# A change to a kernel

A Trainium2 kernel in raw Bass. Each change is traced through the code before it is run; then its result is given, and at the end why.

## The inputs

From the reference program:

~~~python
kernel_name = 'mk_conv_seq_d4_conv_nchw256_r4_36d872'
~~~

The reference program's inputs, by name, type and shape:

~~~text
x: float32 [4, 64, 16, 16]
L0_conv_Wq: float32 [32, 64]
L0_conv_bq: float32 [32]
L0_conv_Wk: float32 [32, 64]
L0_conv_bk: float32 [32]
L0_conv_Wv: float32 [64, 64]
L0_conv_bv: float32 [64]
L1_conv_Wf: float32 [8, 64]
L1_conv_bf: float32 [8]
L1_conv_Wg: float32 [8, 64]
L1_conv_bg: float32 [8]
L1_conv_Wh: float32 [64, 64]
L1_conv_bh: float32 [64]
L1_conv_gamma: float32 [1]
L2_conv_Wq: float32 [64, 64]
L2_conv_Wk: float32 [64, 64]
L2_conv_Wv: float32 [64, 64]
L2_conv_gamma: float32 [1]
L3_conv_gn_w: float32 [64]
L3_conv_gn_b: float32 [64]
L3_conv_qkv_w: float32 [192, 64]
L3_conv_qkv_b: float32 [192]
L3_conv_proj_w: float32 [64, 64]
L3_conv_proj_b: float32 [64]
L3_conv_gproj_w: float32 [64, 64]
L3_conv_gproj_b: float32 [64]
~~~

## The kernel

This version passes the check below.

~~~python
from contextlib import ExitStack
import numpy as np
import concourse.bass as bass
from concourse import mybir
B, C, N = 4, 64, 256
PAIRS = 2
P = 128
HALF = N // 2
HID0 = 32
HID1 = 8
HEADS, HD = 8, 8
GROUP = 2
KINDS3 = 3
Q_LOW = (2, 3)
K_LOW = (1, 3)
QUAD = 32
MAXROW = KINDS3 * HD
HPG = P // QUAD
EPS = 1e-5
VALUES0 = 4
GROUPS = [
    [("w0", P), ("cols", 16)],
    [("ident", P), ("w1", P), ("wv1", P), ("vb1", P)],
    [("nq2", P), ("nk2", P), ("wv2", P), ("gavg", P)],
    [("wq3", P), ("wk3", P), ("wv3", P), ("wg3", P), ("wp3", P)],
    [("wv0", P)],
]
COLS = ["b0", "b1", "bv0", "gamma1", "gamma2", "bq3", "bk3", "ones_rows",
        "gn_w", "gn_b", "proj_b", "gproj_b", "minus_ones_rows", "bv3"]
def places():
    at, where, spans = 0, {}, []
    for group in GROUPS:
        first = at
        for name, width in group:
            where[name] = (at, width)
            at += width
        spans.append((first, at))
    return where, spans, at
def conv_attention_chain(nc: bass.Bass, x: bass.AP, pack: bass.AP, out: bass.AP):
    f32, f32r = mybir.dt.float32, mybir.dt.float32r
    ALU, ACT, AX = mybir.AluOpType, mybir.ActivationFunctionType, mybir.AxisListType
    where, spans, width = places()
    x_pairs = x.rearrange("(p b) c h w -> p (b c) (h w)", p=PAIRS)
    out_pairs = out.rearrange("(p b) c h w -> p (b c) (h w)", p=PAIRS)
    R = range(PAIRS)
    UNITS = 4 * PAIRS
    with ExitStack() as ctx:
        def sb(name, shape, dt=f32):
            return ctx.enter_context(nc.sbuf_tensor(name, shape, dt))
        def pair_sb(name, shape, dt=f32):
            return [sb(f"{name}{p}", shape, dt) for p in R]
        def pair_sem(name):
            return [ctx.enter_context(nc.semaphore(f"{name}{p}")) for p in R]
        W = sb("W", [P, width])
        def w(name):
            a, n = where[name]
            return W[:, a:a + n]
        def col(name):
            a = where["cols"][0] + COLS.index(name)
            return W[:, a:a + 1]
        ident = w("ident")
        ident_r = sb("ident_r", [P, P], f32r)
        idle = sb("idle", [P, N], f32r)
        one_rows = sb("one_rows", [P, P])
        feature_bias = sb("feature_bias", [P, 2])
        X = pair_sb("X", [P, N])
        Qs = pair_sb("Q", [P, N])
        K0s = pair_sb("K0", [2 * HID0, N])
        A2 = sb("A2", [P, P])
        V = pair_sb("V", [P, 2, P])
        VS = pair_sb("VS", [P, 2, P])
        NM = [[sb(f"NM{p}{b}", [P, 2]) for b in range(2)] for p in R]
        SUM = pair_sb("SUM", [P, 2, 2])
        RS = pair_sb("RS", [P, 2, 2])
        RB = pair_sb("RB", [P, N])
        ATT = pair_sb("ATT", [P, N])
        E = [[sb(f"E{p}{b}", [P, 2, N]) for b in range(2)] for p in R]
        ET = [[sb(f"ET{p}{b}", [P, 2, N]) for b in range(2)] for p in R]
        ST6 = pair_sb("ST6", [P, 6])
        MV = pair_sb("MV", [P, 2])
        GM = pair_sb("GM", [P, 8])
        half_pow = sb("half_pow", [P, 1])
        XN = pair_sb("XN", [P, N])
        QH, QL = pair_sb("QH", [P, N], f32r), pair_sb("QL", [P, N], f32r)
        KH, KL = pair_sb("KH", [P, N], f32r), pair_sb("KL", [P, N], f32r)
        sel = {k: sb(f"sel_{k}", [P, 2, HEADS, QUAD], f32r) for k in ("qh", "ql", "kh", "kl")}
        QKS = [sb(f"QKS{i}", [P, 2, N], f32r) for i in range(4)]
        QSA = [sb(f"QSA{i}", [P, N], f32r) for i in range(2)]
        NM3 = [sb(f"NM3{i}", [P, 2, HPG]) for i in range(2)]
        AUGW = [sb(f"AUGW{i}", [P, 2, P], f32r) for i in range(2)]
        E3 = [sb(f"E3{i}", [P, HPG, 2, N]) for i in range(2)]
        VA = pair_sb("VA", [P, 2, 2, HEADS, QUAD])
        OS = [sb(f"OS{i}", [P, 2, N]) for i in range(2)]
        R3 = [sb(f"R3{i}", [P, 4, HPG]) for i in range(2)]
        ON = pair_sb("ON", [P, 2, 2, C])
        OT = pair_sb("OT", [P, N])
        Y = pair_sb("Y", [P, N])
        PS = [ctx.enter_context(nc.psum_tensor(f"PS{p}", [P, 2048], f32)) for p in R]
        bank_a = [PS[p][:, 0:512] for p in R]
        bank_b = [PS[p][:, 512:1024] for p in R]
        bank_c = [PS[p][:, 1024:1536] for p in R]
        bank_d = [PS[p][:, 1536:2048] for p in R]
        s_low, s_high = PS[0][:, 0:1024], PS[1][:, 1024:2048]
        t_banks, mix_bank, turn_bank = PS[1][:, 0:1024], bank_c[0], bank_a[0]
        stack_bank = bank_d[0]
        t_late = PS[1][:, 1024:2048]
        k3_banks = [bank_b[0][:, 0:N], bank_c[1][:, 0:N]]
        q3_banks = [bank_a[0][:, 0:N], mix_bank[:, 0:N]]
        v3_banks = [bank_c[0][:, 0:N], bank_d[1][:, N:2 * N]]
        turn_late, back_late, spare_late = bank_b[1], bank_c[1], bank_d[1]
        x_loaded = pair_sem("x_loaded")
        w_loaded = [ctx.enter_context(nc.semaphore(f"w_loaded{g}")) for g in range(len(GROUPS))]
        prep_vector = ctx.enter_context(nc.semaphore("prep_vector"))
        ones_set = ctx.enter_context(nc.semaphore("ones_set"))
        idle_set = ctx.enter_context(nc.semaphore("idle_set"))
        prep_pool = ctx.enter_context(nc.semaphore("prep_pool"))
        q_made, k_made, v_made = pair_sem("q_made"), pair_sem("k_made"), pair_sem("v_made")
        q_out, k_out, v_out = pair_sem("q_out"), pair_sem("k_out"), pair_sem("v_out")
        a2_made = ctx.enter_context(nc.semaphore("a2_made"))
        a2_out = ctx.enter_context(nc.semaphore("a2_out"))
        scores = pair_sem("scores")
        maxima = pair_sem("maxima")
        exps = pair_sem("exps")
        recips = pair_sem("recips")
        rows_made, rows_out = pair_sem("rows_made"), pair_sem("rows_out")
        attended = pair_sem("attended")
        turned = pair_sem("turned")
        turned_out = pair_sem("turned_out")
        turned_out1 = pair_sem("turned_out1")
        mixed = pair_sem("mixed")
        x_new = pair_sem("x_new")
        stat = pair_sem("stat")
        group_mean, rstd, xn_out, gfeat_made = (pair_sem(n) for n in
                                                ("group_mean", "rstd", "xn_out", "gfeat_made"))
        q_high, q_low, k_high, k_low = (pair_sem(n) for n in ("q_high", "q_low", "k_high", "k_low"))
        stacked, stack_out, scores3, maxima3, max_high, max_parts = (
            ctx.enter_context(nc.semaphore(n)) for n in
            ("stacked", "stack_out", "scores3", "maxima3", "max_high", "max_parts"))
        aug_made, aug_out, scores_t, exps3, mixed3 = (
            ctx.enter_context(nc.semaphore(n)) for n in
            ("aug_made", "aug_out", "scores_t", "exps3", "mixed3"))
        o_out, o_out_v, turned3, recips3, on_out = (
            ctx.enter_context(nc.semaphore(n))
            for n in ("o_out", "o_out_v", "turned3", "recips3", "on_out"))
        out_bias_made = ctx.enter_context(nc.semaphore("out_bias_made"))
        back_made, ot_out, proj_made = (
            ctx.enter_context(nc.semaphore(n)) for n in ("back_made", "ot_out", "proj_made"))
        y_out, stored = pair_sem("y_out"), pair_sem("stored")
        def rows_of_maxima(u):
            return AUGW[u % 2][:, :, :].rearrange("q h (j r) -> q h j r", r=QUAD)
        def t_of(u, two):
            return t_late if two == 1 and u >= 6 else t_banks
        def mix_of(u):
            if u == 6:
                return bank_b[0][:, 0:N]
            if u == 7:
                return bank_a[1][:, 0:N]
            return mix_bank[:, u % 2 * N:(u % 2 + 1) * N]
        def score_banks(u, two):
            if u == 0 and two == 1:
                return t_banks
            return s_low if two == 0 or u < 2 else s_high
        block = ctx.enter_context(nc.Block())
        @block.sync
        def _(sp):
            for p in R:
                sp.dma_start(X[p][:, :], x_pairs[p]).then_inc(x_loaded[p], 16)
            for g, (a, z) in enumerate(spans):
                if g not in (0, VALUES0):
                    sp.dma_start(W[:, a:z], pack[:, a:z]).then_inc(w_loaded[g], 16)
            for p in R:
                sp.wait_ge(y_out[p], 1)
                sp.dma_start(out_pairs[p], Y[p][:, :]).then_inc(stored[p], 16)
            for p in R:
                sp.wait_ge(stored[p], 16)
        ZEROED = 2 * PAIRS + len(sel) + 1
        PREPARED = ZEROED + PAIRS + 1 + 2 * KINDS3
        @block.gpsimd
        def _(pool):
            pool.memset(one_rows[:, :], 1.0).then_inc(ones_set, 1)
            for p in R:
                pool.memset(AUGW[p][:, :, :].bitcast(f32), 0.0).then_inc(prep_pool, 1)
                pool.memset(VA[p][:, :, :, :, :], 0.0).then_inc(prep_pool, 1)
            for k in sel:
                pool.memset(sel[k][:, :, :, :].bitcast(f32), 0.0).then_inc(prep_pool, 1)
            pool.memset(half_pow[:, :], -0.5).then_inc(prep_pool, 1)
            pool.wait_ge(prep_pool, ZEROED)
            for p in R:
                pool.memset(VA[p].rearrange("t h b e r -> t (h b e) r")[:, :, HD:HD + 1], 1.0)\
                    .then_inc(prep_pool, 1)
            pool.wait_ge(w_loaded[1], 16)
            pool.tensor_copy(ident_r[:, :], ident).then_inc(prep_pool, 1)
            fold = ident.rearrange("p (b h d) -> p b h d", b=2, d=HD)
            for side, low in (("q", Q_LOW), ("k", K_LOW)):
                for kind in range(KINDS3):
                    part = side + ("l" if kind in low else "h")
                    pool.tensor_copy(sel[part][:, :, :, kind * HD:(kind + 1) * HD], fold)\
                        .then_inc(prep_pool, 1)
            def group_rstd(p):
                pool.wait_ge(stat[p], 5)
                pool.tensor_tensor(GM[p][:, 3:4], GM[p][:, 2:3], half_pow[:, :], ALU.pow)\
                    .then_inc(rstd[p], 1)
            def parts_of_maxima(u):
                rows, maxima_u = rows_of_maxima(u), NM3[u % 2][:, :, :]
                pool.wait_ge(maxima3, 2 * u + 2)
                if u >= 2:
                    pool.wait_ge(aug_made, u - 1)
                pool.tensor_copy(rows[:, :, :, MAXROW], maxima_u).then_inc(max_high, 1)
                pool.wait_ge(max_high, u + 1)
                pool.tensor_tensor(rows[:, :, :, MAXROW + 1], maxima_u,
                                   rows[:, :, :, MAXROW].bitcast(f32), ALU.subtract)\
                    .then_inc(max_parts, 1)
            group_rstd(0)
            group_rstd(1)
            parts_of_maxima(0)
            for u in range(1, UNITS):
                parts_of_maxima(u)
        @block.tensor
        def _(pe):
            def keep_clock(n, bank):
                for _ in range(n):
                    pe.matmul(bank[:, 0:N], idle[:, 0:P], idle[:, :], start=True, stop=True)
            def halves(t, rows, half):
                return t[rows, half * HALF:(half + 1) * HALF]
            def values(layer, tokens, p):
                if layer == 0:
                    pe.wait_ge(w_loaded[VALUES0], 16)
                bank = v3_banks[p] if layer == 3 else bank_c[p][:, 0:N]
                if layer == 3 and p == 1:
                    pe.wait_ge(stat[1], 10)
                for half in range(2):
                    mm = pe.matmul(bank[:, half * P:(half + 1) * P],
                                   tokens[:, half * HALF:(half + 1) * HALF], w(f"wv{layer}"),
                                   start=True, stop=True)
                mm.then_inc(v_made[p], 1)
            def values1(p):
                if p == 0:
                    pe.wait_ge(ones_set, 1)
                for half in range(2):
                    to = bank_c[p][:, N + half * P:N + (half + 1) * P]
                    pe.matmul(to, one_rows[:, :], w("vb1"), start=True, stop=False)
                    mm = pe.matmul(to, X[p][:, half * HALF:(half + 1) * HALF], w("wv1"),
                                   start=False, stop=True)
                mm.then_inc(v_made[p], 1)
            def spread_reciprocals(layer, p):
                pe.wait_ge(recips[p], layer + 1)
                if layer == 0 and p == 1:
                    pe.wait_ge(rows_out[0], 1)
                elif layer == 2:
                    pe.wait_ge(rows_out[1 - p], 1 + p)
                for half in range(2):
                    at = p * N + half * HALF
                    for b in range(2):
                        mm = pe.matmul(bank_d[1][b * C:(b + 1) * C, at:at + HALF],
                                       RS[p][:, b, half:half + 1].broadcast_to([P, C]),
                                       ident, start=True, stop=True)
                mm.then_inc(rows_made[p], 1)
            def project(layer, p):
                if layer == 0:
                    pe.wait_ge(x_loaded[p], 16)
                    if p == 0:
                        pe.wait_ge(w_loaded[0], 16)
                else:
                    if p == 0:
                        pe.wait_ge(w_loaded[layer], 16)
                    pe.wait_ge(x_new[p], layer)
                if layer == 2 and p == 0:
                    pe.wait_ge(a2_out, 1)
                lhs = A2[:, :] if layer == 2 else w(f"w{layer}")
                pe.matmul(bank_a[p][:, 0:N], lhs, X[p][:, :], start=True, stop=True)\
                    .then_inc(q_made[p], 1)
            def query_key_product():
                pe.wait_ge(w_loaded[2], 16)
                pe.matmul(bank_d[0][:, 0:P], w("nq2"), w("nk2"), start=True, stop=True)\
                    .then_inc(a2_made, 1)
            def out_bias_product():
                pe.wait_ge(w_loaded[3], 16)
                pe.matmul(bank_d[0][:, P:P + 1], w("wp3"), col("bv3"), start=True,
                          stop=True).then_inc(out_bias_made, 1)
            def score(layer, p):
                pe.wait_ge(q_out[p], layer + 1)
                if layer < 2:
                    pe.wait_ge(k_out[p], layer + 1)
                lhs = Qs[p]
                rhs = X[p] if layer == 2 else K0s[p]
                size = C if layer == 2 else QUAD
                for half in range(2):
                    for b in range(2):
                        rows = slice(b * size, (b + 1) * size)
                        bank = (bank_a, bank_b)[b][p]
                        mm = pe.matmul(bank[:, half * N:(half + 1) * N], halves(lhs, rows, half),
                                       rhs[rows, :], start=True, stop=True)
                        if half == 1:
                            mm.then_inc(scores[p], 1)
            def turn(layer, b, p):
                bank = (bank_a, bank_b)[b][p]
                pe.wait_ge(exps[p], 2 * layer + b + 1)
                if layer == 0 and p == 0 and b == 0:
                    pe.wait_ge(w_loaded[1], 16)
                for m in range(2):
                    for n in range(2):
                        tp = pe.transpose(bank[:, m * N + n * HALF:m * N + (n + 1) * HALF],
                                          E[p][b][:, n, m * HALF:(m + 1) * HALF], ident)
                tp.then_inc(turned[p], 1)
            def mix(layer, p):
                pe.wait_ge(v_out[p], layer + 1)
                if layer != 1:
                    pe.wait_ge(turned_out[p], layer // 2 + 1)
                    pe.wait_ge(turned_out1[p], layer // 2 + 1)
                lhs, rhs = (VS[p], E[p]) if layer == 1 else (V[p], ET[p])
                for m in range(2):
                    for b in range(2):
                        mm = pe.matmul(bank_c[p][b * C:(b + 1) * C, 0:N],
                                       lhs[:, m, b * C:(b + 1) * C], rhs[b][:, m, :],
                                       start=(m == 0), stop=(m == 1))
                mm.then_inc(mixed[p], 1)
            def group_means(p):
                pe.wait_ge(stat[p], 2)
                pe.matmul(bank_d[p][:, 0:2], w("gavg"), MV[p][:, :], start=True, stop=True)\
                    .then_inc(group_mean[p], 1)
            def project3(p):
                if p == 0:
                    pe.wait_ge(w_loaded[3], 16)
                pe.wait_ge(stat[p], 8)
                pe.matmul(bank_d[p][:, 0:1], w("wg3"), GM[p][:, 6:7], start=True, stop=True)\
                    .then_inc(gfeat_made[p], 1)
                pe.wait_ge(xn_out[p], 1)
                pe.matmul(k3_banks[p], w("wk3"), XN[p][:, :], start=True, stop=True)\
                    .then_inc(k_made[p], 1)
                if p == 1:
                    pe.wait_ge(v_out[0], 4)
                pe.matmul(q3_banks[p], w("wq3"), XN[p][:, :], start=True, stop=True)\
                    .then_inc(q_made[p], 1)
            def stack(u):
                p, b, g = u // 4, u // 2 % 2, u % 2
                if u == 0:
                    pe.wait_ge(prep_pool, PREPARED)
                elif u < 3:
                    pe.wait_ge(stack_out, u)
                else:
                    pe.wait_ge(aug_out, u - 2)
                    if u == 3:
                        keep_clock(2, stack_bank)
                for i, side, hi, lo, high, low in ((1, "k", KH, KL, k_high, k_low),
                                                   (0, "q", QH, QL, q_high, q_low)):
                    if u % 4 == 0:
                        pe.wait_ge(high[p], 1)
                        pe.wait_ge(low[p], 1)
                    for part, t in (("h", hi), ("l", lo)):
                        lhs = sel[side + part][:, b, g * HPG:(g + 1) * HPG, :]
                        mm = pe.matmul(stack_bank[:, i * N:(i + 1) * N],
                                       lhs.rearrange("c h r -> c (h r)"), t[p][:, :],
                                       start=(part == "h"), stop=(part == "l"))
                mm.then_inc(stacked, 1)
            def score3(u, two):
                pe.wait_ge(stack_out, u + 1)
                if u == 2 and two == 1:
                    pe.wait_ge(k_low[1], 1)
                    pe.wait_ge(v_out[1], 4)
                elif u in (1, 2):
                    pe.wait_ge(maxima3, 2 * u - 1 + 2 * two if u == 1 else 4)
                elif u > 2:
                    pe.wait_ge(maxima3, 2 * u - 1 + two)
                bank = score_banks(u, two)
                for half in range(2):
                    for j in (2 * two, 2 * two + 1):
                        rows = slice(j * QUAD, j * QUAD + MAXROW)
                        at = (j % 2) * 2 * N + half * N
                        mm = pe.matmul(bank[:, at:at + N],
                                       QKS[u % 4][rows, 0, half * HALF:(half + 1) * HALF],
                                       QKS[u % 4][rows, 1, :], start=True, stop=True)
                mm.then_inc(scores3, 1)
            def max_rows(u):
                pe.wait_ge(max_parts, u + 1)
                if u + 2 < UNITS:
                    pe.wait_ge(stack_out, u + 3)
                else:
                    pe.wait_ge(aug_out, u)
                    pe.wait_ge(on_out, 1)
                for half in range(2):
                    mm = pe.matmul(stack_bank[:, half * HALF:(half + 1) * HALF],
                                   AUGW[u % 2][:, half, :], ident_r[:, :], start=True, stop=True)
                mm.then_inc(aug_made, 1)
            def score_t(u, two):
                pe.wait_ge(aug_out, u + 1)
                if u == 0 and two == 0:
                    pe.wait_ge(turned_out[1], 2)
                    pe.wait_ge(turned_out1[1], 2)
                elif u == 6 and two == 1:
                    pe.wait_ge(maxima3, 2 * UNITS)
                elif u == 7:
                    pe.wait_ge(exps3, 13 + two)
                else:
                    pe.wait_ge(exps3, 2 * u + two)
                for m in range(2):
                    for j in (2 * two, 2 * two + 1):
                        rows = slice(j * QUAD, (j + 1) * QUAD)
                        at = (j % 2) * 2 * N + m * N
                        mm = pe.matmul(t_of(u, two)[:, at:at + N],
                                       QKS[u % 4][rows, 1, m * HALF:(m + 1) * HALF],
                                       QSA[u % 2][rows, :], start=True, stop=True)
                mm.then_inc(scores_t, 1)
            def mix3(u):
                p, b, g = u // 4, u // 2 % 2, u % 2
                pe.wait_ge(exps3, 2 * u + 2)
                pe.wait_ge(v_out[p], 4)
                if u == 0:
                    pe.wait_ge(q_low[1], 1)
                if u in (2, 4):
                    pe.wait_ge(o_out, u // 2)
                if u == 6:
                    pe.wait_ge(maxima3, 2 * UNITS - 1)
                for m in range(2):
                    for j in range(HPG):
                        mm = pe.matmul(mix_of(u)[j * QUAD:(j + 1) * QUAD, :],
                                       VA[p][:, m, b, g * HPG + j, :], E3[u % 2][:, j, m, :],
                                       start=(m == 0), stop=(m == 1))
                mm.then_inc(mixed3, 1)
            def turn3(batch, groups, n):
                if n in (3, 4):
                    pe.wait_ge(o_out_v, n - 2)
                else:
                    pe.wait_ge(o_out, (1, 2, 3)[n // 2])
                if n in (2, 3, 5):
                    pe.wait_ge(on_out, n - 1)
                if n == 1:
                    pe.wait_ge(aug_out, 6)
                if n == 2:
                    pe.wait_ge(maxima3, 2 * UNITS - 1)
                if n == 4:
                    pe.wait_ge(exps3, 15)
                bank = (stack_bank, turn_bank, turn_bank, turn_late)[batch]
                for g in groups:
                    for half in range(2):
                        at = (2 * g + half) * P
                        tp = pe.transpose(bank[:, at:at + P],
                                          OS[batch % 2][:, g, half * HALF:(half + 1) * HALF], ident)
                tp.then_inc(turned3, 1)
            def back3(p):
                pe.wait_ge(on_out, (2, 5)[p])
                pe.wait_ge(aug_out, UNITS)
                bank = (stack_bank, back_late)[p]
                if p == 1:
                    pe.wait_ge(exps3, 2 * UNITS)
                for half in range(2):
                    tp = pe.transpose(bank[:, half * HALF:(half + 1) * HALF],
                                      ON[p][:, half, :, :].rearrange("q b c -> q (b c)"), ident)
                tp.then_inc(back_made, 1)
            def out3(p):
                pe.wait_ge(ot_out, p + 1)
                bank = (stack_bank, back_late)[p]
                pe.matmul(bank[:, 0:N], w("wp3"), OT[p][:, :], start=True, stop=True)\
                    .then_inc(proj_made, 1)
            pe.wait_ge(idle_set, 1)
            keep_clock(9, bank_d[0])
            project(0, 0)
            keep_clock(3, bank_d[0])
            project(0, 1)
            score(0, 0)
            score(0, 1)
            values(0, X[0], 0)
            values(0, X[1], 1)
            keep_clock(3, bank_d[0])
            turn(0, 0, 0)
            turn(0, 1, 0)
            spread_reciprocals(0, 0)
            mix(0, 0)
            query_key_product()
            turn(0, 0, 1)
            project(1, 0)
            turn(0, 1, 1)
            score(1, 0)
            spread_reciprocals(0, 1)
            mix(0, 1)
            values1(0)
            project(1, 1)
            values1(1)
            score(1, 1)
            mix(1, 0)
            project(2, 0)
            score(2, 0)
            values(2, X[0], 0)
            out_bias_product()
            mix(1, 1)
            turn(2, 0, 0)
            project(2, 1)
            turn(2, 1, 0)
            score(2, 1)
            spread_reciprocals(2, 0)
            mix(2, 0)
            keep_clock(4, bank_b[0])
            turn(2, 0, 1)
            values(2, X[1], 1)
            group_means(0)
            turn(2, 1, 1)
            spread_reciprocals(2, 1)
            keep_clock(6, bank_b[0])
            project3(0)
            mix(2, 1)
            stack(0)
            values(3, XN[0], 0)
            score3(0, 0)
            score3(0, 1)
            stack(1)
            group_means(1)
            keep_clock(4, bank_c[1])
            score3(1, 0)
            stack(2)
            keep_clock(6, bank_c[1])
            max_rows(0)
            keep_clock(4, bank_c[1])
            score_t(0, 0)
            project3(1)
            score3(1, 1)
            score_t(0, 1)
            values(3, XN[1], 1)
            stack(3)
            score3(2, 0)
            max_rows(1)
            pe.wait_ge(q_low[1], 1)
            keep_clock(4, mix_bank)
            score_t(1, 0)
            score3(2, 1)
            stack(4)
            keep_clock(2, mix_bank)
            score_t(1, 1)
            score3(3, 0)
            mix3(0)
            max_rows(2)
            score3(3, 1)
            score_t(2, 0)
            stack(5)
            score3(4, 0)
            score3(4, 1)
            score_t(2, 1)
            max_rows(3)
            mix3(1)
            score_t(3, 0)
            stack(6)
            score3(5, 0)
            score3(5, 1)
            score_t(3, 1)
            max_rows(4)
            mix3(2)
            score_t(4, 0)
            stack(7)
            score3(6, 0)
            score3(6, 1)
            score_t(4, 1)
            max_rows(5)
            mix3(3)
            score_t(5, 0)
            turn3(0, (0, 1), 1)
            score3(7, 0)
            score3(7, 1)
            score_t(5, 1)
            max_rows(6)
            mix3(4)
            score_t(6, 0)
            mix3(5)
            score_t(6, 1)
            max_rows(7)
            turn3(1, (0, 1), 2)
            score_t(7, 0)
            score_t(7, 1)
            mix3(6)
            turn3(2, (0, 1), 3)
            turn3(3, (0,), 4)
            mix3(7)
            back3(0)
            pe.wait_ge(exps3, 2 * UNITS)
            keep_clock(1, spare_late)
            turn3(3, (1,), 5)
            out3(0)
            keep_clock(2, spare_late)
            back3(1)
            keep_clock(3, spare_late)
            out3(1)
        @block.scalar
        def _(act):
            def queries(layer, p):
                if layer == 0 and p == 0:
                    act.wait_ge(w_loaded[0], 16)
                act.wait_ge(q_made[p], layer + 1)
                if layer < 2:
                    rows = slice(0, 2 * HID0)
                    act.activation(Qs[p][rows, :], bank_a[p][rows, 0:N], ACT.Identity,
                                   bias=col(f"b{layer}")[rows, :]).then_inc(q_out[p], 1)
                else:
                    act.activation(Qs[p][:, :], bank_a[p][:, 0:N], ACT.Copy).then_inc(q_out[p], 1)
            def product_out():
                act.wait_ge(a2_made, 1)
                act.activation(A2[:, :], bank_d[0][:, 0:P], ACT.Copy).then_inc(a2_out, 1)
            def values_copy(layer, p):
                act.wait_ge(v_made[p], layer + 1)
                act.activation(V[p][:, :, :].rearrange("t h c -> t (h c)"), bank_c[p][:, 0:N],
                               ACT.Copy).then_inc(v_out[p], 1)
            def exponents(layer, b, p):
                bank = (bank_a, bank_b)[b][p]
                act.wait_ge(maxima[p], 2 * layer + b + 1)
                for half in range(2):
                    e = act.activation(E[p][b][:, half, :], bank[:, half * N:(half + 1) * N],
                                       ACT.Exp, bias=NM[p][b][:, half:half + 1],
                                       accum_out=SUM[p][:, b, half:half + 1])
                e.then_inc(exps[p], 1)
            def reciprocals_copy(layer, p):
                act.wait_ge(rows_made[p], layer // 2 + 1)
                act.activation(RB[p][:, :], bank_d[1][:, p * N:(p + 1) * N], ACT.Copy)\
                    .then_inc(rows_out[p], 1)
            def turned_copy(layer, p):
                act.wait_ge(turned[p], 2 * (layer // 2) + 1)
                act.activation(ET[p][0][:, :, :].rearrange("m h n -> m (h n)"), bank_a[p][:, :],
                               ACT.Copy).then_inc(turned_out[p], 1)
            def high_parts(p):
                act.wait_ge(k_made[p], 1)
                act.wait_ge(stat[p], 9)
                act.activation(KH[p][:, :], k3_banks[p], ACT.Identity, bias=GM[p][:, 2:3])\
                    .then_inc(k_high[p], 1)
                act.wait_ge(q_made[p], 4)
                act.activation(QH[p][:, :], q3_banks[p], ACT.Identity, bias=col("bq3"))\
                    .then_inc(q_high[p], 1)
            def values3(p):
                act.wait_ge(v_made[p], 4)
                if p == 0:
                    act.wait_ge(prep_pool, PREPARED)
                act.activation(VA[p].rearrange("t h b e r -> t (h b) e r")[:, :, :, 0:HD],
                               v3_banks[p].rearrange("t (x e d) -> t x e d", e=HEADS, d=HD),
                               ACT.Copy).then_inc(v_out[p], 1)
            def stack_copy(u):
                act.wait_ge(stacked, u + 1)
                if u >= 4:
                    act.wait_ge(scores_t, 2 * u - 6)
                act.activation(QKS[u % 4][:, :, :].rearrange("r i n -> r (i n)"), stack_bank[:, :],
                               ACT.Identity, bias=col("ones_rows")).then_inc(stack_out, 1)
            def exps_t(u, two):
                act.wait_ge(scores_t, 2 * u + two + 1)
                if u >= 2:
                    act.wait_ge(mixed3, u - 1)
                act.activation(
                    E3[u % 2][:, 2 * two:2 * two + 2, :, :].rearrange("k j m q -> k (j m q)"),
                    t_of(u, two)[:, :], ACT.Exp, scale=float(HD) ** -0.5).then_inc(exps3, 1)
            def o_copy(batch):
                act.wait_ge(mixed3, 2 * batch + 2)
                if batch == 3:
                    act.wait_ge(turned3, 2)
                    act.activation(OS[1][:, 1, :], mix_of(7), ACT.Copy).then_inc(o_out, 1)
                else:
                    act.activation(OS[batch][:, :, :].rearrange("r g q -> r (g q)"), mix_bank[:, :],
                                   ACT.Copy).then_inc(o_out, 1)
            def ot_copy(p):
                act.wait_ge(back_made, p + 1)
                act.activation(OT[p][:, :], (stack_bank, back_late)[p][:, 0:N], ACT.Copy)\
                    .then_inc(ot_out, 1)
            for g in (0, VALUES0):
                a, z = spans[g]
                act.dma_start(W[:, a:z], pack[:, a:z]).then_inc(w_loaded[g], 16)
            act.preload_act_table(ACT.Exp)
            queries(0, 0)
            queries(0, 1)
            exponents(0, 0, 0)
            exponents(0, 1, 0)
            values_copy(0, 0)
            turned_copy(0, 0)
            values_copy(0, 1)
            reciprocals_copy(0, 0)
            exponents(0, 0, 1)
            exponents(0, 1, 1)
            product_out()
            queries(1, 0)
            turned_copy(0, 1)
            reciprocals_copy(0, 1)
            exponents(1, 0, 0)
            exponents(1, 1, 0)
            queries(1, 1)
            exponents(1, 0, 1)
            queries(2, 0)
            exponents(1, 1, 1)
            values_copy(2, 0)
            exponents(2, 0, 0)
            exponents(2, 1, 0)
            queries(2, 1)
            turned_copy(2, 0)
            reciprocals_copy(2, 0)
            exponents(2, 0, 1)
            exponents(2, 1, 1)
            turned_copy(2, 1)
            values_copy(2, 1)
            reciprocals_copy(2, 1)
            high_parts(0)
            stack_copy(0)
            values3(0)
            stack_copy(1)
            stack_copy(2)
            exps_t(0, 0)
            high_parts(1)
            exps_t(0, 1)
            stack_copy(3)
            values3(1)
            exps_t(1, 0)
            stack_copy(4)
            exps_t(1, 1)
            exps_t(2, 0)
            stack_copy(5)
            exps_t(2, 1)
            o_copy(0)
            exps_t(3, 0)
            stack_copy(6)
            exps_t(3, 1)
            exps_t(4, 0)
            stack_copy(7)
            exps_t(4, 1)
            o_copy(1)
            exps_t(5, 0)
            exps_t(5, 1)
            exps_t(6, 0)
            exps_t(6, 1)
            exps_t(7, 0)
            exps_t(7, 1)
            o_copy(3)
            ot_copy(0)
            ot_copy(1)
        @block.vector
        def _(dve):
            dve.memset(idle[:, :].bitcast(f32), 0.0).then_inc(idle_set, 1)
            dve.wait_ge(w_loaded[0], 16)
            for i, name in enumerate(("bk3", "proj_b")):
                dve.scalar_tensor_tensor(feature_bias[:, i:i + 1], col("gproj_b"), 0.1, col(name),
                                         ALU.mult, ALU.add).then_inc(prep_vector, 1)
            def keys(layer, p):
                rows = slice(2 * HID0, 4 * HID0)
                dve.wait_ge(q_made[p], layer + 1)
                dve.tensor_scalar(K0s[p][:, :], bank_a[p][rows, 0:N], col(f"b{layer}")[rows, :],
                                  None, ALU.add).then_inc(k_out[p], 1)
            def row_maxima(layer, b, p):
                bank = (bank_a, bank_b)[b][p]
                dve.wait_ge(scores[p], 2 * layer + b + 1)
                dve.tensor_reduce(NM[p][b][:, :], bank.rearrange("r (h c) -> r h c", h=2), AX.X,
                                  ALU.max, negate=True).then_inc(maxima[p], 1)
            def reciprocals(layer, p):
                dve.wait_ge(exps[p], 2 * layer + 2)
                dve.reciprocal(RS[p][:, :, :], SUM[p][:, :, :]).then_inc(recips[p], 1)
            def scale_values(p):
                dve.wait_ge(v_made[p], 2)
                dve.wait_ge(recips[p], 2)
                dve.tensor_tensor(
                    VS[p].rearrange("t h (b c) -> t h b c", b=2),
                    bank_c[p][:, N:2 * N].rearrange("t (h b c) -> t h b c", h=2, b=2),
                    RS[p].rearrange("t b h -> t h b").unsqueeze(3).broadcast_to([P, 2, 2, C]),
                    ALU.mult).then_inc(v_out[p], 1)
            def turned_copy(layer, p):
                dve.wait_ge(turned[p], 2 * (layer // 2) + 2)
                dve.tensor_copy(ET[p][1][:, :, :].rearrange("m h n -> m (h n)"), bank_b[p][:, :])\
                    .then_inc(turned_out1[p], 1)
            def residual(layer, p):
                dve.wait_ge(mixed[p], layer + 1)
                if layer == 1:
                    dve.scalar_tensor_tensor(X[p][:, :], bank_c[p][:, 0:N], col("gamma1"),
                                             X[p][:, :], ALU.mult, ALU.add).then_inc(x_new[p], 1)
                    return
                dve.wait_ge(rows_out[p], layer // 2 + 1)
                dve.tensor_tensor(ATT[p][:, :], bank_c[p][:, 0:N], RB[p][:, :], ALU.mult)\
                    .then_inc(attended[p], 1)
                dve.wait_ge(attended[p], layer // 2 + 1)
                dve.scalar_tensor_tensor(X[p][:, :], ATT[p][:, :],
                                         col("bv0" if layer == 0 else "gamma2"), X[p][:, :],
                                         ALU.add if layer == 0 else ALU.mult, ALU.add)\
                    .then_inc(x_new[p], 1)
            def small(p, n, ins):
                ins.then_inc(stat[p], 1)
                dve.wait_ge(stat[p], n)
            def statistics(p):
                dve.wait_ge(x_new[p], 3)
                small(p, 1, dve.bn_stats(ST6[p][:, :], X[p][:, :]))
                small(p, 2, dve.bn_aggr(MV[p][:, :], ST6[p][:, :]))
            def group_variance(p):
                m = GM[p]
                dve.wait_ge(group_mean[p], 1)
                dve.tensor_tensor(m[:, 0:1], MV[p][:, 0:1], bank_d[p][:, 0:1], ALU.subtract)\
                    .then_inc(stat[p], 1)
                small(p, 4, dve.tensor_scalar(m[:, 7:8], bank_d[p][:, 1:2], EPS, None, ALU.add))
                small(p, 5, dve.scalar_tensor_tensor(m[:, 2:3], m[:, 0:1], m[:, 0:1], m[:, 7:8],
                                                     ALU.mult, ALU.add))
            def normalise(p):
                m = GM[p]
                dve.wait_ge(rstd[p], 1)
                small(p, 6, dve.tensor_tensor(m[:, 4:5], m[:, 3:4], col("gn_w"), ALU.mult))
                small(p, 7, dve.scalar_tensor_tensor(m[:, 5:6], bank_d[p][:, 0:1], m[:, 4:5],
                                                     col("gn_b"), ALU.mult, ALU.subtract))
                dve.scalar_tensor_tensor(m[:, 6:7], MV[p][:, 0:1], m[:, 4:5], m[:, 5:6],
                                         ALU.mult, ALU.subtract).then_inc(stat[p], 1)
                dve.tensor_scalar(XN[p][:, :], X[p][:, :], m[:, 4:5], m[:, 5:6], ALU.mult,
                                  ALU.subtract).then_inc(xn_out[p], 1)
            def out_bias():
                dve.wait_ge(out_bias_made, 1)
                dve.wait_ge(prep_vector, 2)
                dve.tensor_tensor(feature_bias[:, 1:2], bank_d[0][:, P:P + 1],
                                  feature_bias[:, 1:2], ALU.add).then_inc(prep_vector, 1)
            def global_feature(p):
                m = GM[p]
                dve.wait_ge(gfeat_made[p], 1)
                if p == 0:
                    dve.wait_ge(prep_vector, 3)
                for column, i in ((2, 0), (1, 1)):
                    dve.scalar_tensor_tensor(m[:, column:column + 1], bank_d[p][:, 0:1], 0.1,
                                             feature_bias[:, i:i + 1], ALU.mult, ALU.add)\
                        .then_inc(stat[p], 1)
            def low_queries(p):
                dve.wait_ge(q_high[p], 1)
                dve.scalar_tensor_tensor(QL[p][:, :], q3_banks[p], col("bq3"),
                                         QH[p][:, :].bitcast(f32), ALU.add, ALU.subtract)\
                    .then_inc(q_low[p], 1)
            def low_keys(p):
                dve.wait_ge(k_high[p], 1)
                dve.scalar_tensor_tensor(KL[p][:, :], k3_banks[p], GM[p][:, 2:3],
                                         KH[p][:, :].bitcast(f32), ALU.add, ALU.subtract)\
                    .then_inc(k_low[p], 1)
            def maxima_of(u, two):
                dve.wait_ge(scores3, 2 * u + two + 1)
                if u >= 2:
                    dve.wait_ge(max_parts, u - 1)
                to = NM3[u % 2][:, :, 2 * two:2 * two + 2].rearrange("q h j -> q j h")
                dve.tensor_reduce(to, score_banks(u, two).rearrange("q (j h k) -> q j h k", j=2, h=2),
                                  AX.X, ALU.max, negate=True).then_inc(maxima3, 1)
            def add_max_rows(u):
                dve.wait_ge(aug_made, u + 1)
                if u >= 2:
                    dve.wait_ge(scores_t, 2 * u - 2)
                dve.scalar_tensor_tensor(QSA[u % 2][:, :], stack_bank[:, 0:N], col("minus_ones_rows"),
                                         QKS[u % 4][:, 0, :].bitcast(f32), ALU.add, ALU.add)\
                    .then_inc(aug_out, 1)
            def o_copy2():
                dve.wait_ge(mixed3, 6)
                dve.wait_ge(turned3, 1)
                dve.tensor_copy(OS[0][:, :, :].rearrange("r g q -> r (g q)"), mix_bank[:, :])\
                    .then_inc(o_out_v, 1)
            def o_copy3():
                dve.wait_ge(mixed3, 7)
                dve.wait_ge(turned3, 2)
                dve.tensor_copy(OS[1][:, 0, :], mix_of(6)).then_inc(o_out_v, 1)
            def divide3(batch, groups, n):
                p, b = divmod(batch, 2)
                dve.wait_ge(turned3, n)
                for_groups = slice(2 * groups[0], 2 * groups[-1] + 2)
                bank = (stack_bank, turn_bank, turn_bank, turn_late)[batch]
                src = bank.rearrange("q (x j r) -> q x j r", x=4, r=QUAD)[:, for_groups]
                dve.reciprocal(R3[batch % 2][:, for_groups, :], src[:, :, :, HD]).then_inc(recips3, 1)
                dve.wait_ge(recips3, n)
                for g in groups:
                    to = ON[p][:, :, b, g * HPG * HD:(g + 1) * HPG * HD]
                    rows = slice(2 * (g - groups[0]), 2 * (g - groups[0]) + 2)
                    d = dve.tensor_tensor(
                        to.rearrange("q h (j d) -> q h j d", d=HD), src[:, rows, :, 0:HD],
                        R3[batch % 2][:, 2 * g:2 * g + 2, :].unsqueeze(3)
                        .broadcast_to([P, 2, HPG, HD]), ALU.mult)
                d.then_inc(on_out, 1)
            def result(p):
                dve.wait_ge(proj_made, p + 1)
                dve.scalar_tensor_tensor(Y[p][:, :], (stack_bank, back_late)[p][:, 0:N],
                                         GM[p][:, 1:2], X[p][:, :], ALU.add, ALU.add)\
                    .then_inc(y_out[p], 1)
            keys(0, 0)
            keys(0, 1)
            row_maxima(0, 0, 0)
            row_maxima(0, 1, 0)
            row_maxima(0, 0, 1)
            row_maxima(0, 1, 1)
            reciprocals(0, 0)
            turned_copy(0, 0)
            residual(0, 0)
            reciprocals(0, 1)
            keys(1, 0)
            turned_copy(0, 1)
            row_maxima(1, 0, 0)
            row_maxima(1, 1, 0)
            residual(0, 1)
            keys(1, 1)
            reciprocals(1, 0)
            scale_values(0)
            row_maxima(1, 0, 1)
            residual(1, 0)
            row_maxima(1, 1, 1)
            reciprocals(1, 1)
            scale_values(1)
            row_maxima(2, 0, 0)
            row_maxima(2, 1, 0)
            residual(1, 1)
            out_bias()
            reciprocals(2, 0)
            turned_copy(2, 0)
            row_maxima(2, 0, 1)
            row_maxima(2, 1, 1)
            residual(2, 0)
            statistics(0)
            reciprocals(2, 1)
            group_variance(0)
            turned_copy(2, 1)
            normalise(0)
            global_feature(0)
            low_keys(0)
            low_queries(0)
            residual(2, 1)
            statistics(1)
            maxima_of(0, 0)
            group_variance(1)
            maxima_of(0, 1)
            normalise(1)
            add_max_rows(0)
            maxima_of(1, 0)
            global_feature(1)
            maxima_of(1, 1)
            low_keys(1)
            low_queries(1)
            add_max_rows(1)
            maxima_of(2, 0)
            maxima_of(2, 1)
            maxima_of(3, 0)
            add_max_rows(2)
            maxima_of(3, 1)
            maxima_of(4, 0)
            add_max_rows(3)
            maxima_of(4, 1)
            maxima_of(5, 0)
            add_max_rows(4)
            maxima_of(5, 1)
            maxima_of(6, 0)
            add_max_rows(5)
            maxima_of(6, 1)
            divide3(0, (0, 1), 1)
            maxima_of(7, 0)
            add_max_rows(6)
            maxima_of(7, 1)
            o_copy2()
            add_max_rows(7)
            divide3(1, (0, 1), 2)
            o_copy3()
            divide3(2, (0, 1), 3)
            divide3(3, (0,), 4)
            divide3(3, (1,), 5)
            result(0)
            result(1)
def packed(i):
    where, _, width = places()
    pack = np.zeros((P, width), np.float32)
    def put(name, t):
        a, n = where[name]
        pack[:t.shape[0], a:a + t.shape[1]] = t
    def both(name, wt):
        a, _ = where[name]
        for b in range(2):
            pack[b * C:(b + 1) * C, a + b * C:a + b * C + wt.shape[1]] = wt
    def column(name, v):
        pack[:, where["cols"][0] + COLS.index(name)] = v
    for side, name in enumerate(("L0_conv_Wq", "L0_conv_Wk")):
        for b in range(2):
            at = where["w0"][0] + (2 * side + b) * HID0
            pack[b * C:(b + 1) * C, at:at + HID0] = i[name].T
    both("wv0", i["L0_conv_Wv"].T)
    both("wv1", i["L1_conv_Wh"].T)
    both("nq2", i["L2_conv_Wq"])
    both("nk2", i["L2_conv_Wk"])
    both("wv2", i["L2_conv_Wv"].T)
    qkv, qkv_b = i["L3_conv_qkv_w"], i["L3_conv_qkv_b"]
    both("wq3", qkv[0:C].T)
    both("wk3", qkv[C:2 * C].T)
    both("wv3", qkv[2 * C:3 * C].T)
    both("wg3", i["L3_conv_gproj_w"].T)
    both("wp3", i["L3_conv_proj_w"].T)
    a, _ = where["w1"]
    for side, name in enumerate(("L1_conv_Wf", "L1_conv_Wg")):
        for b in range(2):
            at = a + side * C + b * QUAD
            pack[b * C:(b + 1) * C, at:at + HID1] = i[name].T
    pack[0:1, where["vb1"][0]:where["vb1"][0] + P] = np.tile(i["L1_conv_bh"], 2)
    column("b0", np.concatenate([np.tile(i["L0_conv_bq"], 2), np.tile(i["L0_conv_bk"], 2)]))
    for side, name in enumerate(("L1_conv_bf", "L1_conv_bg")):
        for b in range(2):
            at = side * C + b * QUAD
            pack[at:at + HID1, where["cols"][0] + COLS.index("b1")] = i[name]
    column("bv0", np.tile(i["L0_conv_bv"], 2))
    column("gamma1", i["L1_conv_gamma"][0])
    column("gamma2", i["L2_conv_gamma"][0])
    column("bq3", np.tile(qkv_b[0:C], 2))
    column("bk3", np.tile(qkv_b[C:2 * C], 2))
    column("bv3", np.tile(qkv_b[2 * C:], 2))
    for name, v in (("gn_w", i["L3_conv_gn_w"]), ("gn_b", i["L3_conv_gn_b"]),
                    ("proj_b", i["L3_conv_proj_b"]), ("gproj_b", i["L3_conv_gproj_b"])):
        column(name, np.tile(v, 2))
    rows = np.arange(P)
    ones = (rows % QUAD == MAXROW) | (rows % QUAD == MAXROW + 1)
    column("ones_rows", ones)
    column("minus_ones_rows", -1.0 * ones)
    put("ident", np.eye(P))
    put("gavg", (rows[:, None] // GROUP == rows[None, :] // GROUP) / GROUP)
    return pack
def kernel(**inputs):
    import concourse.bacc as bacc
    from concourse.bass_utils import run_bass_kernel_spmd
    inputs = {k: np.asarray(v) for k, v in inputs.items()}
    arrays = {"x": np.ascontiguousarray(inputs["x"]), "pack": packed(inputs)}
    nc = bacc.Bacc("TRN2", target_bir_lowering=False, num_devices=1)
    args = [nc.dram_tensor(n, a.shape, mybir.dt.from_np(a.dtype), kind="ExternalInput").ap()
            for n, a in arrays.items()]
    args.append(nc.dram_tensor("out", (B, C, 16, 16), mybir.dt.float32, kind="ExternalOutput").ap())
    conv_attention_chain(nc, *args)
    return run_bass_kernel_spmd(nc, [arrays], core_ids=[0]).results[0]["out"]
~~~

## The check

Each version is built for the chip and then run in the instruction-level simulator with its race detector on. The run must end, and the outputs must be finite and agree with the reference within bounds. A version can fail by a data race, a semaphore race, a deadlock, NaN or inf, wrong values, a read of memory that it has not written, or a refusal by the build. The simulator fills memory that was never written with NaN and refuses most reads of bytes that still belong to an earlier tile.

## Change 1, to the kernel above

~~~diff
--- before.py
+++ after.py
@@ -107,6 +107,7 @@
         k3_banks = [bank_b[0][:, 0:N], bank_c[1][:, 0:N]]
         q3_banks = [bank_a[0][:, 0:N], mix_bank[:, 0:N]]
         v3_banks = [bank_c[0][:, 0:N], bank_d[1][:, N:2 * N]]
+        late_turn = bank_d[0][:, 0:N]
         turn_late, back_late, spare_late = bank_b[1], bank_c[1], bank_d[1]
         x_loaded = pair_sem("x_loaded")
         w_loaded = [ctx.enter_context(nc.semaphore(f"w_loaded{g}")) for g in range(len(GROUPS))]
@@ -127,6 +128,7 @@
         turned = pair_sem("turned")
         turned_out = pair_sem("turned_out")
         turned_out1 = pair_sem("turned_out1")
+        turned_out_late = ctx.enter_context(nc.semaphore("turned_out_late"))
         mixed = pair_sem("mixed")
         x_new = pair_sem("x_new")
         stat = pair_sem("stat")
@@ -297,9 +299,12 @@
                 pe.wait_ge(exps[p], 2 * layer + b + 1)
                 if layer == 0 and p == 0 and b == 0:
                     pe.wait_ge(w_loaded[1], 16)
+                if layer == 2 and p == 0 and b == 1:
+                    pe.wait_ge(prep_vector, 3)
                 for m in range(2):
                     for n in range(2):
-                        tp = pe.transpose(bank[:, m * N + n * HALF:m * N + (n + 1) * HALF],
+                        to = late_turn if b == 1 and p == 0 and m == 1 else bank[:, m * N:(m + 1) * N]
+                        tp = pe.transpose(to[:, n * HALF:(n + 1) * HALF],
                                           E[p][b][:, n, m * HALF:(m + 1) * HALF], ident)
                 tp.then_inc(turned[p], 1)
             def mix(layer, p):
@@ -307,6 +312,8 @@
                 if layer != 1:
                     pe.wait_ge(turned_out[p], layer // 2 + 1)
                     pe.wait_ge(turned_out1[p], layer // 2 + 1)
+                    if p == 0:
+                        pe.wait_ge(turned_out_late, layer // 2 + 1)
                 lhs, rhs = (VS[p], E[p]) if layer == 1 else (V[p], ET[p])
                 for m in range(2):
                     for b in range(2):
@@ -454,11 +461,10 @@
             pe.wait_ge(idle_set, 1)
             keep_clock(9, bank_d[0])
             project(0, 0)
-            keep_clock(3, bank_d[0])
+            values(0, X[0], 0)
             project(0, 1)
             score(0, 0)
             score(0, 1)
-            values(0, X[0], 0)
             values(0, X[1], 1)
             keep_clock(3, bank_d[0])
             turn(0, 0, 0)
@@ -611,6 +617,9 @@
                 act.wait_ge(turned[p], 2 * (layer // 2) + 1)
                 act.activation(ET[p][0][:, :, :].rearrange("m h n -> m (h n)"), bank_a[p][:, :],
                                ACT.Copy).then_inc(turned_out[p], 1)
+            def turned_copy_late(layer):
+                act.wait_ge(turned[0], 2 * (layer // 2) + 2)
+                act.activation(ET[0][1][:, 1, :], late_turn, ACT.Copy).then_inc(turned_out_late, 1)
             def high_parts(p):
                 act.wait_ge(k_made[p], 1)
                 act.wait_ge(stat[p], 9)
@@ -657,10 +666,11 @@
             act.preload_act_table(ACT.Exp)
             queries(0, 0)
             queries(0, 1)
+            values_copy(0, 0)
             exponents(0, 0, 0)
             exponents(0, 1, 0)
-            values_copy(0, 0)
             turned_copy(0, 0)
+            turned_copy_late(0)
             values_copy(0, 1)
             reciprocals_copy(0, 0)
             exponents(0, 0, 1)
@@ -678,8 +688,9 @@
             values_copy(2, 0)
             exponents(2, 0, 0)
             exponents(2, 1, 0)
+            turned_copy(2, 0)
             queries(2, 1)
-            turned_copy(2, 0)
+            turned_copy_late(2)
             reciprocals_copy(2, 0)
             exponents(2, 0, 1)
             exponents(2, 1, 1)
@@ -749,6 +760,9 @@
                     ALU.mult).then_inc(v_out[p], 1)
             def turned_copy(layer, p):
                 dve.wait_ge(turned[p], 2 * (layer // 2) + 2)
+                if p == 0:
+                    dve.tensor_copy(ET[0][1][:, 0, :], bank_b[0][:, 0:N]).then_inc(turned_out1[0], 1)
+                    return
                 dve.tensor_copy(ET[p][1][:, :, :].rearrange("m h n -> m (h n)"), bank_b[p][:, :])\
                     .then_inc(turned_out1[p], 1)
             def residual(layer, p):
~~~

### Trace

1. The diff, in order.
- `late_turn = bank_d[0][:, 0:N]`: new name for PS[0] columns 1536 to 1791, in the bank also called `stack_bank`.
- `turned_out_late`: one new semaphore.
- `turn`: for b=1, p=0, the m=1 transposes go to `late_turn`; layer 2 adds a wait on `prep_vector` 3.
- `mix`: p=0 in layers 0 and 2 also waits on `turned_out_late`.
- PE order: `values(0, X[0], 0)` moves between the two layer 0 projections; `keep_clock(3, bank_d[0])` leaves.
- ACT: new `turned_copy_late(layer)`; `values_copy(0, 0)` goes before the exponents; `turned_copy(2, 0)` goes before `queries(2, 1)`; the late copies are inserted.
- DVE `turned_copy`, p=0: copies only `bank_b[0][:, 0:N]` into `ET[0][1][:, 0, :]`.

2. Layout. The old code put block (m, n) at m*256+n*128 of bank_b and copied 512 columns to `ET` flattened as (h n), so h is m. Now m=0, n=0,1 lands at bank_b columns 0 and 128, copied to `ET[0][1][:, 0, :]`. m=1 lands at late_turn columns 0 and 128, copied to `ET[0][1][:, 1, :]`. All 512 columns have one writer each, and both sides of each copy are [128, 256]. The destinations of the two copies are disjoint. Both engines may read PSUM fp32, and neither reads the other's bank here.

3. Semaphore counts. `turned[0]` rises with turn(0,0,0)=1, turn(0,1,0)=2, turn(2,0,0)=3, turn(2,1,0)=4. The late copy waits for 2*(layer//2)+2, so 2 then 4. The increment sits on the last transpose (m=1, n=1); the Trainium skill's TensorE page says matmuls complete in program order, so the m=0 blocks are done too. `turned_out_late` reaches 1 then 2, and `mix` asks for layer//2+1, 1 then 2. Layer 1 is excluded by `if layer != 1`.

4. Does anything touch bank_d[0] while layer 0 uses it? Before turn(0,1,0), only `keep_clock` writes it, on PE. After it come `spread_reciprocals(0, 0)`, which writes bank_d[1], then `mix(0, 0)`, which waits for `turned_out_late` 1. `query_key_product` writes bank_d[0][:, 0:128] only behind that mix. The ACT read has finished by then, for both data and bank.

5. Does the layer 2 transpose destroy the A2 product? `product_out` reads columns 0:128 and raises `a2_out`; `project(2, 0)` waits for it, and precedes turn(2,1,0) on PE. The product is already in SBUF.

6. Does it destroy the output bias at column 128? `out_bias_product` writes bank_d[0][:, P:P+1], inside late_turn. DVE `out_bias` reads it and increments `prep_vector`. The two early `scalar_tensor_tensor` calls give 1 and 2, and out_bias itself waits for 2, so 3 means its read is complete. The added line `pe.wait_ge(prep_vector, 3)` covers exactly layer 2, p=0, b=1. That line orders the overwrite behind the read and keeps the engines apart in the bank.

7. Can that new wait close a cycle? DVE reaches out_bias through `row_maxima(2, 1, 0)`, needing scores[0]=6 from score(2,0), and `residual(1, 1)`, needing mixed[1]=2 from mix(1,1). PE issues both before turn(2,1,0). `out_bias_made` is also issued before mix(1,1). DVE needs nothing from turn(2,1,0) until `turned_copy(2, 0)`, after out_bias. No cycle forms.

8. After the layer 2 use, who writes bank_d[0]? PE continues with score(2,1) in PS[1], spread_reciprocals(2,0) in bank_d[1], and mix(2,0), which waits for `turned_out_late` 2. `group_means(0)` writes columns 0:2 later. `keep_clock(4, bank_b[0])` also stands behind mix(2,0), which waits for `turned_out1[0]` 2, so the DVE read of bank_b[0] is over.

9. `ET[0][1]` reuse. The late copy of layer 2 overwrites bytes read by mix(0,0). It waits for turned[0]=4, raised by a PE transpose behind mix(0,0), so the read is complete. The DVE half waits on the same value.

10. The moved values matmul. It waits for w_loaded[4], whose DMA ACT issues before any wait; X[0] was waited for in project(0,0). It writes bank_c[0], which has no earlier user. `values_copy(0, 0)` waits v_made[0]=1, after queries(0,1), which needs only project(0,1). PE gets to project(0,1) without anything from that copy. The next writer of bank_c[0], mix(0,0), waits v_out[0]=1. The removed keep_clock wrote idle products nobody read.

11. ACT order, layer 0. exponents(0,1,0) gives exps[0]=2, so turn(0,1,0) can run; then turned_copy and the late copy follow. PE needs only earlier ACT work: score(0,1) needs queries(0,1), and turn(0,0,0) needs exps[0]=1. After `values_copy(0, 1)`, the rest of ACT stands behind the wait on rows_made[0], whose spread precedes mix(0,0) and needs only the DVE reciprocals.

12. ACT order, layer 2. `turned_copy(2, 0)` waits turned[0]=3. turn(2,0,0) needs exps[0]=5, already issued, and stands behind mix(1,1), which needs v_out[1]=2 from scale_values(1). That needs exps[1]=4 from exponents(1,1,1), issued earlier on ACT. Then queries(2,1) needs project(2,1), which needs x_new[1]=2 from residual(1,1). The late copy needs turn(2,1,0), which is independent of q_out[1]=3. score(2,1) then gets q_out[1]=3 from the finished queries. The chain advances.

13. Bank overlap during turned_copy(2,0): it reads bank_a[0], while PE works in bank_a[1], bank_b[0] and bank_d[0]. These are separate banks. bank_b[0] may be rewritten by turn(2,1,0) because exps[0]=6 follows both the maxima and the exponent reads.

14. Other consumers of the split signal. `score_t(0, 0)` waits on turned_out1[1], whose copy is unchanged. Later layer 3 users of bank_b[0] come behind mix(2,0) on PE.

15. Forecast. No fault was found. The riskiest access is the layer 2 transpose over column 128 of bank_d[0], which still holds the bias product; `pe.wait_ge(prep_vector, 3)` closes it, and the `turned_out_late` wait in `mix` protects the later overwrite. The version should pass.

Verdict before the run: it passes the check (chance of passing: 95 in 100).

### Result

The version passed the check.

## Why change 1 passed

A near version failed with a data race:

~~~text
PsumBankConflict: PSUM bank conflict (core 0): PE WRITE(PS0) and the earlier DVE READ(PS0) both use PSUM bank 3, partitions 0-31, and nothing orders them: the earlier instruction is DVE instruction #32 and engine PE is only synchronized with DVE instructions through #31.
Prior Instruction I-1021 : DVE TensorTensor wait:S[prep_vector]>=2 out=[dt.float32@feature_bias_set+1:[[2, 128], [1, 1]]] in=[dt.float32@PS0_set+1664:[[2048, 128], [1, 1]], dt.float32@feature_bias_set+1:[[2, 128], [1, 1]]] op=AluOpType.add  update:S[prep_vector]++1
[cut]
~~~

From that version to this one:

~~~diff
--- before.py
+++ after.py
@@ -300,4 +300,6 @@
                 if layer == 0 and p == 0 and b == 0:
                     pe.wait_ge(w_loaded[1], 16)
+                if layer == 2 and p == 0 and b == 1:
+                    pe.wait_ge(prep_vector, 3)
                 for m in range(2):
                     for n in range(2):
~~~

The fragile place is the layer 2 use of `late_turn`, PS[0] columns 1536 to 1791. `out_bias_product` leaves its result in column 1664 of PS[0] (`bank_d[0][:, P:P + 1]`), and DVE `out_bias` reads it. PE then reaches `turn(2, 1, 0)`, whose m=1 transposes overwrite that column. The Trainium skill's PSUM page says two engines must be kept apart by bank and quadrant.

The near version lacks `pe.wait_ge(prep_vector, 3)`. Its message names the earlier read: DVE #32, a TensorTensor add with input `PS0_set+1664`, in bank 3. That is `out_bias`. PE was synchronized only through #31. Counting the DVE stream from its first memset as #1, #31 is `residual(1, 1)`, which PE knows through `x_new[1]` 2 in `project(2, 1)`. So PE stopped one instruction short. The PE write is likely the m=1 transpose of `turn(2, 1, 0)`; its line is cut.

The two early additions raise `prep_vector` to 2 and `out_bias` raises it to 3, so the wait covers exactly that read. It closes no cycle: `out_bias` needs only PE work issued before this turn. The later PE write, `group_means(0)`, follows `mix(2, 0)`, which waits for `turned_out_late` 2. The deciding rule comes from the message and the skill page. Chip behaviour: not run.

The trace in hindsight. The forecast was right. Step 6 decided it: it found column 128 of `bank_d[0]` inside `late_turn`, counted `prep_vector` as 1, 2, then 3, and tied the wait to layer 2, p=0, b=1. Step 7 showed that the wait can be met, and step 8 covered the next writer of the bank. The near run confirms the overlap that step 6 described, and the pass settles for the simulator the doubts about deadlock in the reordered ACT work of steps 11 and 12.

To carry over. When a PSUM output moves into a bank with other tenants, list every earlier read or write of that bank on other engines and find, for each of those engines, the wait that covers its last one, even if it uses a single column.
